# Decoder layer: attention, FP8-rounded cross product, gated FFN and routed experts

A Trainium2 kernel in raw Bass, and a series of changes to it. Each change is traced through the code, then its result is given.

The first block normalises the input, splits weights and activations into high and low parts for three-pass matmuls, and rounds the context in `ctx_quantise`. The second block rounds the activations in `quantise`, multiplies them with the context, normalises again, and runs the gated feed-forward with per-token expert rows gathered from `table_dram`. Rounding to four significant bits is done by adding a magnitude that the scalar engine made with `ROUND_TO_4_BITS` and taking it away again on the vector engine. Loads and stores go out from the sync engine, gathers from GpSimd, and the buffers `stage`, `scratch` and `x2_tok` are reused between steps. Within each block, counting semaphores order the producers and consumers.

## The inputs

The reference program's inputs, by name, type and shape:

~~~text
x: float32 [4, 512, 512]
ctx_2048: float32 [4, 512, 512]
mask_Bx1xS2_ff0: float32 [4, 1, 512]
L0_attn_W_in: float32 [512, 1536]
L0_attn_b_in: float32 [1536]
L0_attn_W_out: float32 [512, 512]
L0_attn_b_out: float32 [512]
L0_attn_gamma: float32 [512]
L0_attn_beta: float32 [512]
L0_ffn_W_q: float32 [512, 128]
L0_ffn_keys: float32 [2, 64, 64]
L0_ffn_down_embed: float32 [1024, 512]
L0_ffn_up_embed: float32 [1024, 512]
L0_ffn_gate_w: float32 [512, 2048]
L0_ffn_up_w: float32 [512, 2048]
L0_ffn_down_w: float32 [2048, 512]
~~~

## The kernel

This version passes the check below. Parts that the changes do not touch are left out, as marked.

~~~python
from contextlib import ExitStack
import numpy as np
import concourse.bass as bass
from concourse import mybir
F32 = mybir.dt.float32
F32R = mybir.dt.float32r
BF16 = mybir.dt.bfloat16
I32 = mybir.dt.int32
U32 = mybir.dt.uint32
ALU = mybir.AluOpType
ACT = mybir.ActivationFunctionType
AX = mybir.AxisListType
P = 128
B, S, D = 4, 512, 512
KC = D // P
NT = B * S // P
TB = S // P
ROT = D // 2
F = 2048
GF = 256
GC = GF // P
NG = F // GF
NE, NK, TOPK, DQ = 1024, 64, 8, 64
LN_EPS = 1e-5
FP8_MAX, AMAX_EPS = 448.0, 1e-12
ROUND_TO_4_BITS = 2.0 ** 20 - 2.0 ** 11
ROUND_SUBNORMAL = 1.5 * 2.0 ** 14
RING = 8
BODY = 8
C_ID, C_MIX, C_IOTA, C_TRIG = 0, P, 4 * P, 4 * P + TOPK
C_ALL = C_TRIG + TB * 2 * P
def shape_constants():
    c = np.zeros((P, C_ALL), np.float32)
    c[:, C_ID:C_ID + P] = np.eye(P)
    i = np.arange(P)
    pair = (i[:, None] // 2 == i[None, :] // 2).astype(np.float64)
    even = (i % 2 == 0)
    c[:, C_MIX:C_MIX + P] = 0.5 * pair
    c[:, C_MIX + P:C_MIX + 2 * P] = np.where(np.eye(P) > 0, 0.5, -0.5 * pair)
    c[:, C_MIX + 2 * P:C_MIX + 3 * P] = 0.5 * pair * np.where(even, -1.0, 1.0)[None, :]
    c[:, C_IOTA:C_IOTA + TOPK] = np.arange(TOPK)
    inv_freq = (np.float32(1.0) / np.float32(10000.0) ** (np.arange(0, ROT, 2, dtype=np.float32) / np.float32(ROT))).astype(np.float32)
    trig = c[:, C_TRIG:].reshape(P, TB, 2, P)
    for t in range(TB):
        pos = (256 * (t // 2) + 2 * np.arange(P) + t % 2).astype(np.float32)
        angle = 2.0 * (pos[:, None] * inv_freq[None, :]).astype(np.float64)
        trig[:, t, 0] = np.cos(angle)
# ... lines 48 to 50 left out
    def __init__(self, eng, sem):
        self.eng, self.sem, self.base, self.n = eng, sem, 0, 0
    def did(self, instruction):
        instruction.then_inc(self.sem, 1)
        self.n += 1
        return self.n
    def wait(self, n=None):
        self.eng.wait_ge(self.sem, self.base + (self.n if n is None else n))
def decoder_layer(nc, x, ctx, mask, w_in, b_in, w_out, b_out, gamma, beta, w_q, keys, down_embed, up_embed,
                  gate_w, up_w, down_w, consts, out):
    x2_dram = nc.dram_tensor("x2_dram", (P, NT * D), F32, kind="Internal").ap()
    table_dram = nc.dram_tensor("table_dram", (NE, 2 * D), F32, kind="Internal").ap()
# ... lines 63 to 71 left out
    with ExitStack() as whole:
        def sem(name):
            return whole.enter_context(nc.semaphore(name))
        def keep(name, shape, dt):
            return whole.enter_context(nc.sbuf_tensor(name, shape, dt))
        gu = [whole.enter_context(nc.psum_tensor(f"gu{i}", [P, 512], F32)) for i in range(4)]
        ob = [whole.enter_context(nc.psum_tensor(f"ob{i}", [P, 512], F32)) for i in range(4)]
# ... lines 79 to 105 left out
        with ExitStack() as first:
            def sb(name, shape, dt):
                return first.enter_context(nc.sbuf_tensor(name, shape, dt))
# ... lines 109 to 156 left out
            def tile(j):
                return xall[:, bass.ds(j * D, D)]
            @block.sync
            def _(sp):
                def load_x(b):
                    sp.dma_start(xall[:, b * TB * D:(b + 1) * TB * D].rearrange("p (k n) -> p k n", k=2), x_tiles[b]).then_inc(x_in[b], 16)
                def load_w(c):
                    if c >= 2:
                        sp.wait_ge(w_hi_done, c - 1)
                        sp.wait_ge(w_lo_done, c - 1)
                        sp.wait_ge(bias_mm, c - 1)
                    sp.dma_start(stage[c % 2][:, 0:3 * D], w_in_v[c]).then_inc(w_raw[c], 16)
                load_x(0)
                sp.dma_start(ident[:], consts[:, C_ID:C_ID + P]).then_inc(ident_in, 16)
                for dst, src in ((gam, gamma), (bet, beta), (b_qin, b_in[0:D])):
                    sp.dma_start(dst[:], src.rearrange("(c p) -> p c", p=P), allow_slow_non_contiguous=True).then_inc(vec_in, 16)
                sp.dma_start(b_kv[:], b_in[D:3 * D].partition_broadcast(P)).then_inc(vec_in, 16)
                sp.dma_start(half_bo[:], b_out.partition_broadcast(P)).then_inc(vec_in, 16)
                for c in range(KC):
                    load_w(c)
# ... lines 177 to 181 left out
                sp.wait_ge(bias_mm, 3)
                sp.dma_start(stage[0][:].rearrange("p (c n) -> p c n", c=KC), w_out_v).then_inc(wo_raw, 16)
                load_x(2)
                load_x(3)
                def load_ctx(b, n):
                    sp.dma_start(stage[1][:].rearrange("p (c n) -> p c n", c=KC), ctx_v[:, bass.ds(b, 1)].squeeze(1)).then_inc(c_in, 16)
                sp.wait_ge(w_hi_done, 4)
                sp.wait_ge(w_lo_done, 4)
# ... lines 190 to 196 left out
                with sp.Fori(1, B) as b:
                    sp.wait_ge(c_quant, b)
                    load_ctx(b, B + b)
                sp.dma_start(table_dram[:, 0:D], down_embed).then_inc(table_in, 16)
                sp.dma_start(table_dram[:, D:2 * D], up_embed).then_inc(table_in, 16)
            @block.gpsimd
            def _(pool):
# ... lines 204 to 207 left out
                def x_rstd(b):
                    pool.wait_ge(var_ready, b + 1)
                    nc.gpsimd.tensor_tensor(rstd[:, b * TB:(b + 1) * TB], var_eps[:, b * TB:(b + 1) * TB], neg_half[:, 0:TB], ALU.pow).then_inc(rstd_ready, 1)
                x_rstd(0)
                def add_bias(b, tiles):
                    for i in tiles:
                        pool.wait_ge(xhat_done, TB * b + i + 1)
                        nc.gpsimd.tensor_tensor(tile(TB * b + i), tile(TB * b + i), half_bo[:], ALU.add).then_inc(xb_done, 1)
                def batch(b, later, more):
                    for i in range(TB):
# ... lines 218 to 239 left out
                per = TB
                with pool.Fori(1, B - 1) as b:
                    own.base, own.n = loop_base + per * (b - 1), 0
                    batch(b, True, True)
                    assert own.n == per
                own.base, own.n = loop_base + per * (B - 2), 0
                batch(B - 1, True, False)
            @block.scalar
            def _(act):
                def high_w(c):
                    act.wait_ge(w_raw[c], 16)
                    nc.scalar.activation(w_hi[:, c, :], stage[c % 2][:, 0:3 * D], ACT.Copy, scale=gam[:, c:c + 1]).then_inc(w_hi_done, 1)
                def high_wo():
                    act.wait_ge(wo_raw, 16)
                    nc.scalar.activation(wo_hi[:].rearrange("p c n -> p (c n)"), stage[0][:], ACT.Copy).then_inc(wo_hi_done, 1)
                def ctx_scale(b):
                    act.wait_ge(c_in, 16 * (B + b + 1))
                    act.wait_ge(scale_done, 1)
                    act.wait_ge(wo_lo_done, 1)
                    nc.scalar.activation(stage[1][:], stage[1][:], ACT.Copy, scale=scale_c[:, 0:1]).then_inc(c_scaled, 1)
                    act.wait_ge(c_scaled, b + 1)
                    nc.scalar.activation(stage[0][:].bitcast(BF16)[:, 0:KC * D], stage[1][:], ACT.Abs, scale=ROUND_TO_4_BITS).then_inc(c_y, 1)
                def high(b, i):
                    act.wait_ge(xt_mm, TB * b + i + 1)
                    nc.scalar.activation(xn_hi[:, :, i * P:(i + 1) * P], ob[i % 2][:].rearrange("p (c t) -> p c t", c=KC), ACT.Copy).then_inc(hi_done, 1)
                def batch(b, later, more):
                    for i in range(TB):
                        act.wait_ge(kv_out, TB * b + i + 1)
                        if later or i >= 2:
                            act.wait_ge(wgt_ready, TB * b + i - 1)
                        for which in range(2):
                            if later or i or which:
                                act.wait_ge(sq_done, 2 * (TB * b + i) + which)
                            nc.scalar.activation(junk[:], kv[:, i % 2, which], ACT.Square, accum_out=norm2[:, i % 2, which:which + 1]).then_inc(sq_done, 1)
                        if i == 1:
                            if later:
                                ctx_scale(b - 1)
                            else:
                                high_wo()
                    def query(c):
                        act.wait_ge(qt_mm, KC * b + c + 1)
                        if later:
                            act.wait_ge(ylo_done, KC * (b - 1) + c + 1)
                        nc.scalar.activation(qT[:, c], ob[2 + c % 2][:], ACT.Identity, bias=b_q[:, c:c + 1]).then_inc(qt_out, 1)
                    def high_y(c):
                        act.wait_ge(qt_out, KC * b + c + 1)
                        if c == 0:
                            act.wait_ge(amul_done, b + 1)
                            if later:
                                act.wait_ge(att_mm, TB * b)
                        nc.scalar.activation(y_hi[:, c], qT[:, c], ACT.Copy, scale=amul[:, c:c + 1]).then_inc(yhi_done, 1)
                    for c in range(KC - 1):
                        query(c)
# ... lines 293 to 315 left out
            def _(dve):
                own = Steps(dve, s_steps)
                def carry():
                    nc.vector.tensor_copy(carrier[:], neg_half[0:1, 0:1])
# ... lines 320 to 334 left out
                def x_stats(b):
                    dve.wait_ge(x_in[b], 16)
                    stats(lambda i: tile(b * TB + i), stat6, lambda i: mv[:, b * TB + i], TB, False)
                    nc.vector.tensor_scalar(var_eps[:, b * TB:(b + 1) * TB], mv[:, b * TB:(b + 1) * TB, 1], LN_EPS, None, ALU.add).then_inc(var_ready, 1)
                def w_split(c):
                    dve.wait_ge(w_raw[c], 16)
                    dve.wait_ge(w_hi_done, c + 1)
                    nc.vector.scalar_tensor_tensor(w_lo[:, c, :], stage[c % 2][:, 0:3 * D], gam[:, c:c + 1], w_hi[:, c, :].bitcast(F32), ALU.mult, ALU.subtract).then_inc(w_lo_done, 1)
                def biases():
                    dve.wait_ge(bias_mm, KC)
                    own.did(nc.vector.tensor_tensor(b_kv[:, 0:D], gu[2][:], b_kv[:, 0:D], ALU.add))
                    own.did(nc.vector.tensor_tensor(b_kv[:, D:2 * D], gu[3][:], b_kv[:, D:2 * D], ALU.add))
                    own.wait()
                    nc.vector.tensor_tensor(b_q[:], ob[2][:, 0:KC], b_qin[:], ALU.add).then_inc(bias_done, 1)
                def wo_split():
                    dve.wait_ge(wo_hi_done, 1)
                    nc.vector.tensor_tensor(wo_lo[:].rearrange("p c n -> p (c n)"), stage[0][:], wo_hi[:].rearrange("p c n -> p (c n)").bitcast(F32), ALU.subtract).then_inc(wo_lo_done, 1)
                def ctx_amax(b):
                    dve.wait_ge(c_in, 16 * (b + 1))
                    nc.vector.tensor_reduce(amax_c[:, b:b + 1], stage[1][:], AX.X, ALU.max, apply_absolute_value=True).then_inc(c_amax, 1)
                def ctx_quantise(b):
                    dve.wait_ge(c_y, b + 1)
                    own.did(nc.vector.scalar_tensor_tensor(stage[1][:], stage[0][:].bitcast(BF16)[:, 0:KC * D], ROUND_SUBNORMAL, stage[1][:], ALU.max, ALU.add))
                    own.wait()
                    nc.vector.scalar_tensor_tensor(ctx_q[:, bass.ds(b * KC * D, KC * D)], stage[0][:].bitcast(BF16)[:, 0:KC * D], ROUND_SUBNORMAL, stage[1][:], ALU.max, ALU.subtract).then_inc(c_quant, 1)
                def largest(amax):
                    own.did(nc.vector.tensor_reduce(amax1[:, 0:1], amax, AX.X, ALU.max))
                    own.wait()
                    nc.vector.tensor_copy(amax1[:, 1:2], amax1[:, 0:1]).then_inc(amax_t, 1)
                def scale_row(k):
                    dve.wait_ge(amax_b, 2 * k + 1)
                    own.did(nc.vector.tensor_reduce(arow[0:1, 0:1], ob[1][0:1, 0:P], AX.X, ALU.max))
                    own.wait()
                    own.did(nc.vector.tensor_scalar(arow[0:1, 1:2], arow[0:1, 0:1], AMAX_EPS, None, ALU.max))
                    own.wait()
                    own.did(nc.vector.reciprocal(arow[0:1, 2:3], arow[0:1, 1:2]))
                    own.wait()
                    nc.vector.tensor_scalar(arow[0:1, 0:1], arow[0:1, 2:3], FP8_MAX, None, ALU.mult).then_inc(arow_done, 1)
                def scale_all(dst, k):
                    dve.wait_ge(amax_b, 2 * k + 2)
                    nc.vector.tensor_copy(dst[:], ob[1][:, 0:2]).then_inc(scale_done, 1)
                def finish_x1(b):
                    dve.wait_ge(rstd2_ready, b + 1)
                    for i in range(TB):
                        own.did(nc.vector.tensor_scalar(tile(TB * b + i), tile(TB * b + i), mv2[:, i, 0:1], rstd2[:, i:i + 1], ALU.subtract, ALU.mult))
                        own.wait()
                        nc.vector.tensor_reduce(amax_x[:, bass.ds(TB * b + i, 1)], tile(TB * b + i), AX.X, ALU.max, apply_absolute_value=True).then_inc(x1_done, 1)
                def normalise(b, i, later):
                    j = TB * b + i
                    if later or i >= 2:
                        dve.wait_ge(xt_mm, j - 1)
                    nc.vector.tensor_scalar(xhat[:, i % 2], tile(j), mv[:, bass.ds(j, 1), 0], rstd[:, bass.ds(j, 1)], ALU.subtract, ALU.mult).then_inc(xhat_done, 1)
                def low(b, i):
                    dve.wait_ge(hi_done, TB * b + i + 1)
                    nc.vector.tensor_tensor(xn_lo[:, :, i * P:(i + 1) * P], ob[i % 2][:].rearrange("p (c t) -> p c t", c=KC),
                                            xn_hi[:, :, i * P:(i + 1) * P].bitcast(F32), ALU.subtract).then_inc(lo_done, 1)
                def products(b, i, later):
                    j = TB * b + i
# ... lines 393 to 398 left out
                    nc.vector.tensor_tensor(k_t, gu[2 * (i % 2)][:], b_kv[:, 0:D], ALU.add)
                    nc.vector.tensor_tensor(v_t, gu[2 * (i % 2) + 1][:], b_kv[:, D:2 * D], ALU.add).then_inc(kv_out, 1)
                    dve.wait_ge(kv_out, j + 1)
                    if later or i:
# ... lines 403 to 411 left out
                def residual(b, i):
                    dve.wait_ge(att_mm, TB * b + i + 1)
                    dve.wait_ge(xb_done, TB * b + i + 1)
                    nc.vector.scalar_tensor_tensor(tile(TB * b + i), tile(TB * b + i), 2.0, ob[2 + i % 2][:], ALU.mult, ALU.add).then_inc(z_done, 1)
                def batch(b, later, more):
                    if later:
# ... lines 418 to 435 left out
                    dve.wait_ge(mix_mm, b + 1)
                    nc.vector.tensor_scalar(amul[:], gu[0][:, 0:KC], 0.5, 0.5, ALU.mult, ALU.add).then_inc(amul_done, 1)
                    for c in range(KC):
                        dve.wait_ge(yhi_done, KC * b + c + 1)
                        if c == 0:
                            dve.wait_ge(amul_done, b + 1)
                        nc.vector.scalar_tensor_tensor(y_lo[:, c], qT[:, c], amul[:, c:c + 1], y_hi[:, c].bitcast(F32), ALU.mult, ALU.subtract).then_inc(ylo_done, 1)
                    for pair in range(2):
                        if more:
# ... lines 445 to 459 left out
                    stats(lambda i: tile(TB * b + i), stat6, lambda i: mv2[:, i], TB, later and more)
                    nc.vector.tensor_scalar(var2[:], mv2[:, :, 1], LN_EPS, None, ALU.add).then_inc(var2_ready, 1)
                x_stats(0)
                dve.wait_ge(rstd_ready, 1)
# ... lines 464 to 499 left out
                def three(dst, lhs_hi, lhs_lo, rhs_hi, rhs_lo, start, stop):
                    nc.tensor.matmul(dst, lhs_hi, rhs_hi, start=start, stop=False)
                    nc.tensor.matmul(dst, lhs_hi, rhs_lo, start=False, stop=False)
                    return nc.tensor.matmul(dst, lhs_lo, rhs_hi, start=False, stop=stop)
                def gather_largest(k):
                    pe.wait_ge(amax_t, k + 1)
                    nc.tensor.transpose(ob[1][0:1, 0:P], amax1[:, 0:1], ident[:]).then_inc(amax_b, 1)
                def spread(k):
                    pe.wait_ge(arow_done, k + 1)
                    nc.tensor.matmul(ob[1][:, 0:2], ones_row[:], arow[0:1, 0:2], start=True, stop=True).then_inc(amax_b, 1)
                def transposes(b, i):
                    pe.wait_ge(xhat_done, TB * b + i + 1)
                    if i >= 2:
                        pe.wait_ge(lo_done, TB * b + i - 1)
                    for c in range(KC):
                        last = nc.tensor.transpose(ob[i % 2][:, c * P:(c + 1) * P], xhat[:, i % 2, c * P:(c + 1) * P], ident[:])
                    last.then_inc(xt_mm, 1)
# ... lines 517 to 533 left out
                    def token_sums(i):
                        pe.wait_ge(prod_done, TB * b + i + 1)
                        pe.wait_ge(wgt_ready, TB * b + i + 1)
                        for c in range(8):
                            last = nc.tensor.matmul(ob[0][:, c:c + 1], prod[:, i % 2, c * P:(c + 1) * P], wgt[:, i % 2], start=(i == 0 and c == 0), stop=(i == TB - 1 and c == 7), skip_group_check=True)
                        last.then_inc(asum_mm, 1)
                    def query(c):
                        if c >= 2:
                            pe.wait_ge(qt_out, KC * b + c - 1)
                        elif later:
                            pe.wait_ge(z_done, TB * b)
                        for k in range(KC):
                            last = three(ob[2 + c % 2][:], w_hi[:, k, c * P:(c + 1) * P], w_lo[:, k, c * P:(c + 1) * P], xn_hi[:, k], xn_lo[:, k], k == 0, k == KC - 1)
                        last.then_inc(qt_mm, 1)
# ... lines 548 to 609 left out
        with ExitStack() as second:
            def sb(name, shape, dt):
                return second.enter_context(nc.sbuf_tensor(name, shape, dt))
# ... lines 613 to 619 left out
            mid = [sb(f"mid{c}", [P, 512], F32) for c in range(GC)]
            h_hi = sb("h_hi", [P, GC, 512], F32R)
            h_lo = sb("h_lo", [P, GC, 512], F32R)
            scratch = sb("scratch", [P, 4 * 2 * D], F32)
            x2_tok = [sb(f"x2_tok{i}", [P, D], F32) for i in range(2)]
            last_row = sb("last_row", [P, 2 * D], F32)
            carrier = sb("carrier2", [1, TOPK], F32)
            junk2 = sb("junk2", [P, D], BF16)
            key_sb = sb("key_sb", [P, 2, 2, NK], F32)
            route8 = sb("route8", [P, TB, 2, TOPK], F32)
            route_i = sb("route_i", [P, TB, 2, TOPK], U32)
            best = sb("best", [P, NT, TOPK], F32)
            pick = sb("pick", [P, NT, TOPK], F32)
            prob = sb("prob", [P, NT, TOPK + 1], F32)
            pick_i = sb("pick_i", [P, NT, TOPK], I32)
            row_i = [sb(f"row_i{i}", [P, TOPK], I32) for i in range(2)]
            denom = sb("denom", [P, NT], F32)
            dots = sb("dots", [P, 2, TOPK + 1], F32)
            gates = sb("gates", [P, 2, TOPK + 1], F32)
            coef = sb("coef", [P, 2, TOPK + 1], F32)
            y_q = [scratch[:, i * D:(i + 1) * D] for i in range(TB)]
            m_q = [half[:, i * D:(i + 1) * D] for half in (scratch[:, 7 * D:8 * D].bitcast(BF16), x2_tok[0][:].bitcast(BF16)) for i in range(2)]
            x_q = scratch[:, 4 * D:6 * D].bitcast(BF16).rearrange("p (t c n) -> p t c n", t=TB, c=KC)
            mask_row = scratch[:, 6 * D:7 * D]
            ctx_f32 = ctx_q[:].bitcast(F32)
            qT = ctx_f32[:, 0:NT * P]
            routing = ctx_f32[:, NT * P:2 * NT * P].rearrange("p (b k s h n) -> p b k s h n", b=B, k=2, s=2, h=2)
            pairs = scratch[:, 0:TB * NK].rearrange("p (t a b) -> p t a b", t=TB, a=TOPK)
            chosen = scratch[:, TB * NK:2 * TB * NK].rearrange("p (t a b) -> p t a b", t=TB, a=TOPK)
            at_u = scratch[:, 2 * TB * NK:2 * TB * NK + 3 * TB * TOPK].bitcast(U32).rearrange("p (w t a) -> p w t a", w=3, t=TB)
            at_f = scratch[:, 3 * TB * NK:3 * TB * NK + 2 * TB * TOPK].rearrange("p (w t a) -> p w t a", w=2, t=TB)
            sel_f = scratch[:, 4 * TB * NK:4 * TB * NK + 4 * TB * TOPK].rearrange("p (w t a) -> p w t a", w=4, t=TB)
            rows = [ctx_f32[:, k * 2 * D:(k + 1) * 2 * D] for k in range(4)] + [scratch[:, k * 2 * D:(k + 1) * 2 * D] for k in range(4)]
            mask_in, w_in_s, key_in, x2_out, row_in, x2_in = sem("mask_in"), [sem("w_in0"), sem("w_in1")], sem("key_in"), [sem(f"x2_out{b}") for b in range(B)], sem("row_in"), [sem("x2_in0"), sem("x2_in1")]
            y_scaled, y_done, q_done, xm_done, cross_mm, z2_done, v3_ready, r3_ready, x2_done, x2t_mm, h2_done, l2_done = (
                sem(n) for n in ("y_scaled", "y_done", "q_done", "xm_done", "cross_mm", "z2_done", "v3_ready", "r3_ready", "x2_done", "x2t_mm", "h2_done", "l2_done"))
            whi_done, wlo_done = sem("whi_done"), sem("wlo_done")
            gate_mm, up_mm, silu_done, mid_done, hhi_done, hlo_done, down_mm, acc_done = (
                sem(n) for n in ("gate_mm", "up_mm", "silu_done", "mid_done", "hhi_done", "hlo_done", "down_mm", "acc_done"))
            query_mm, query_out, route_mm, route_out, soft_in, exp_done = (sem(n) for n in ("query_mm", "query_out", "route_mm", "route_out", "soft_in", "exp_done"))
            idx_ready, row_got, dot_done, gate_done, coef_done, pick_done = sem("idx_ready"), [sem(f"row_got{k}") for k in range(TOPK)], sem("dot_done"), sem("gate_done"), sem("coef_done"), sem("pick_done")
            key_zero, rows_clear, carried = sem("key_zero"), sem("rows_clear"), sem("carried")
            var_out, rstd_out, y_out, stored = sem("var_out"), sem("rstd_out"), sem("y_out"), sem("stored")
            block = second.enter_context(nc.Block())
            def tile(j):
                return xall[:, bass.ds(j * D, D)]
            def load_index(g, r):
                return 3 * g + r + 1 if not isinstance(g, int) or g else r
            LOOP_TILES, LAST_TILES, LAST_UNITS = 6, NT - 2 * 6, 6
            def slots(tiles, n):
                order = [(t, k) for t in range(tiles) for k in range(TOPK + 1)]
                return [order[len(order) * s // n:len(order) * (s + 1) // n] for s in range(n)]
            LOOP_SLOTS = slots(LOOP_TILES, GC * BODY)
            LAST_SLOTS = slots(LAST_TILES, GC * LAST_UNITS) + [[]] * (GC * (BODY - LAST_UNITS))
            ROWS_EARLY, ROWS_LATE = (0, 1, 6, 7), (2, 3, 4, 5)
            @block.sync
            def _(sp):
                loads = [0]
                def load(m, g, r):
                    if not isinstance(m, int) or m >= 2:
                        sp.wait_ge(whi_done, m - 1)
                        sp.wait_ge(wlo_done, m - 1)
                    half, done = w_stage[loads[0] % 2], w_in_s[loads[0] % 2]
                    loads[0] += 1
                    if r == 3:
                        sp.dma_start(half[:, 0:KC * P].rearrange("p (c n) -> p c n", c=KC), w_q_v).then_inc(done, 16)
                    elif r == 2:
                        sp.dma_start(half[:].rearrange("p (c n) -> p c n", c=GC), down_v[:, bass.ds(g, 1)].squeeze(1)).then_inc(done, 16)
                    else:
                        sp.dma_start(half[:].rearrange("p (c n) -> p c n", c=KC), (gate_v, up_v)[r][:, :, bass.ds(g * GF, GF)]).then_inc(done, 16)
                def load_mask(b):
                    if b:
                        sp.wait_ge(xm_done, TB * b)
                    sp.dma_start(mask_row, mask[b, 0].partition_broadcast(P)).then_inc(mask_in, 16)
                def store_x2(b):
                    sp.wait_ge(x2_done, TB * (b + 1))
                    sp.dma_start(x2_dram[:, b * TB * D:(b + 1) * TB * D], xall[:, b * TB * D:(b + 1) * TB * D]).then_inc(x2_out[b], 16)
                def load_x2(t, par):
                    if not isinstance(t, int) or t >= 2:
                        sp.wait_ge(dot_done, (TOPK + 1) * (t - 1))
                    sp.dma_start(x2_tok[par][:], x2_dram[:, bass.ds(t * D, D)]).then_inc(x2_in[par], 16)
                load_mask(0)
                load(0, 0, 0)
                load(1, 0, 1)
                sp.wait_ge(key_zero, 1)
                for half in range(2):
                    for s in range(2):
                        sp.dma_start(key_sb[half * DQ:(half + 1) * DQ, s, half], keys[s]).then_inc(key_in, 16)
                sp.wait_ge(table_in, 32)
                sp.dma_start(last_row[:], table_dram[NE - 1].partition_broadcast(P)).then_inc(row_in, 16)
                load(2, 0, 2)
                load(3, 0, 3)
                load_mask(1)
                store_x2(0)
                load(4, 1, 0)
                load_mask(2)
                store_x2(1)
                load(5, 1, 1)
                load_mask(3)
                store_x2(2)
                load(6, 1, 2)
                store_x2(3)
                for b in range(B):
                    sp.wait_ge(x2_out[b], 16)
                load_x2(0, 0)
                load_x2(1, 1)
                for r in range(3):
                    load(load_index(2, r), 2, r)
                def body(gg, tiles, t0, last):
                    queue = [("w", g, r) for g in range(1 if last else 2) for r in range(3)]
                    more = [t for t in range(tiles) if not last or t + 2 < tiles]
                    while queue or more:
                        if queue:
                            _, g, r = queue.pop(0)
                            load(load_index(2 * gg + 1 + g, r), 2 * gg + 1 + g, r)
                        if more:
                            t = more.pop(0)
                            load_x2(t0 + t + 2, t % 2)
                start = loads[0]
                with sp.Fori(1, 3) as gg:
                    body(gg, LOOP_TILES, (gg - 1) * LOOP_TILES, False)
                assert (loads[0] - start) % 2 == 0
                body(3, LAST_TILES, 2 * LOOP_TILES, True)
                for b in range(B):
                    for k in range(2):
                        sp.wait_ge(y_out, TB * b + 2 * k + 2)
# ... lines 746 to 748 left out
            def parts(g_set, r):
                return (gate_s[g_set], up_s[g_set], down_s[g_set], wq_s)[r]
            def flat(ap, r):
                return ap.rearrange("p c n -> p (c n)") if r == 3 else ap[:].rearrange("p c n -> p (c n)")
            def stage_of(r, slot):
                return w_stage[slot][:, 0:KC * P] if r == 3 else w_stage[slot][:]
            def slot_parity(ahead, r):
                return (3 * (1 + ahead) + r + 1) % 2
            @block.gpsimd
            def _(pool):
                own = Steps(pool, s_psteps)
                own.base, own.n = 0, TB * B
                def low_w(m, g_set, r, slot):
                    pool.wait_ge(whi_done, m + 1)
                    hi, lo = parts(g_set, r)
                    nc.gpsimd.tensor_tensor(flat(lo, r), stage_of(r, slot), flat(hi, r).bitcast(F32), ALU.subtract).then_inc(wlo_done, 1)
                def low_h(n, c):
                    pool.wait_ge(hhi_done, GC * n + c + 1)
                    nc.gpsimd.tensor_tensor(h_lo[:, c], mid[c][:], h_hi[:, c].bitcast(F32), ALU.subtract).then_inc(hlo_done, 1)
                def add_mask(b):
                    pool.wait_ge(mask_in, 16 * (b + 1))
                    for i in range(TB):
                        pool.wait_ge(x1t_mm, TB * b + i + 1)
                        nc.gpsimd.tensor_tensor(tile(TB * b + i), tile(TB * b + i), mask_row, ALU.add).then_inc(xm_done, 1)
                def power(b):
                    pool.wait_ge(v3_ready, b + 1)
                    if b:
                        pool.wait_ge(x2_done, TB * b)
                    nc.gpsimd.tensor_tensor(rstd2[:], var2[:], neg_half[:, 0:TB], ALU.pow).then_inc(r3_ready, 1)
                def gather(t, k, par):
                    if k == 0:
                        pool.wait_ge(idx_ready, t + 1)
                    if not isinstance(t, int) or t >= 1:
                        pool.wait_ge(pick_done, (TOPK + 1) * (t - 1) + k + 1)
                        pool.wait_ge(carried, TOPK * t + k)
                    nc.gpsimd.tensor_tensor(carrier[0:1, k:k + 1], neg_half[0:1, 0:1], neg_half[0:1, 0:1], ALU.mult).then_inc(carried, 1)
                    nc.gpsimd.indirect_dma_start(rows[k], None, table_dram[:, :], bass.IndirectOffsetOnAxis(ap=row_i[par][:, k:k + 1], axis=0),
                                                 bounds_check=NE - 1, oob_is_err=False).then_inc(row_got[k], 16)
                def gather_first(i):
                    pool.wait_ge(rows_clear, i + 1)
                    gather(0, (ROWS_EARLY + ROWS_LATE)[i], 0)
# ... lines 790 to 829 left out
                def final_power(b):
                    pool.wait_ge(var_out, b + 1)
                    if b:
                        pool.wait_ge(y_out, TB * b)
                    nc.gpsimd.tensor_tensor(rstd2[:], var2[:], neg_half[:, 0:TB], ALU.pow).then_inc(rstd_out, 1)
                def follow(picks, t0, last):
                    for t, k in picks:
                        if k < TOPK and not (last and t == LAST_TILES - 1):
                            gather(t0 + t + 1, k, (t + 1) % 2)
# ... lines 839 to 843 left out
            def _(act):
# ... lines 845 to 855 left out
                def w_count(m, slot):
                    return 8 * (m - slot) + 16
                def scaled(b):
                    for i in range(TB):
                        j = TB * b + i
                        act.wait_ge(x1t_mm, j + 1)
                        if j >= TB:
                            act.wait_ge(q_done, j - TB + 1)
                        nc.scalar.activation(y_q[i], gu[i][:], ACT.Copy, scale=scale_x[:, 0:1]).then_inc(y_scaled, 1)
                        act.wait_ge(y_scaled, j + 1)
                        nc.scalar.activation(m_q[i], y_q[i], ACT.Abs, scale=ROUND_TO_4_BITS).then_inc(y_done, 1)
                def high_x2(b):
                    for i in range(TB):
                        j = TB * b + i
                        act.wait_ge(x2t_mm, j + 1)
                        nc.scalar.activation(x2_hi[:, :, j * P:(j + 1) * P], gu[i][:].rearrange("p (c t) -> p c t", c=KC), ACT.Copy).then_inc(h2_done, 1)
# ... lines 872 to 880 left out
                def expert(t, t_par, k):
                    pos = (TOPK + 1) * t + k
                    act.wait_ge(dot_done, pos + 1)
                    nc.scalar.activation(gates[:, t_par, k:k + 1], dots[:, t_par, k:k + 1], ACT.Silu).then_inc(gate_done, 1)
                    act.wait_ge(gate_done, pos + 1)
                    nc.scalar.activation(coef[:, t_par, k:k + 1], gates[:, t_par, k:k + 1], ACT.Copy, scale=prob[:, bass.ds(t, 1), k]).then_inc(coef_done, 1)
                scaled(0)
                high_w(0, 0, 0, 0, 0)
# ... lines 889 to 910 left out
                def clear_row(k):
                    nc.scalar.activation(rows[k], neg_half[:, 0:1].broadcast_to([P, 2 * D]), ACT.Copy, scale=0.0).then_inc(rows_clear, 1)
                for n in range(TB, BODY):
                    unit(n, 0)
# ... lines 915 to 937 left out
            def _(dve):
                own = Steps(dve, s_steps)
                own.base, own.n = 0, first_steps[0]
                def quantise(b, tiles):
                    for i in tiles:
# ... lines 943 to 948 left out
                        own.wait()
                        nc.vector.scalar_tensor_tensor(x_q[:, i].rearrange("p c n -> p (c n)"), m, ROUND_SUBNORMAL, y, ALU.max, ALU.subtract).then_inc(q_done, 1)
                def residual(b, tiles):
                    for i in tiles:
                        j = TB * b + i
                        dve.wait_ge(cross_mm, j + 1)
                        dve.wait_ge(xm_done, j + 1)
                        nc.vector.scalar_tensor_tensor(tile(j), ob[i][:], unscale[:], tile(j), ALU.mult, ALU.add).then_inc(z2_done, 1)
                        dve.wait_ge(z2_done, j + 1)
                        own.did(nc.vector.bn_stats(stat6[:, i], tile(j)))
                def variance(ready):
                    own.wait()
                    for i in range(TB):
                        own.did(nc.vector.bn_aggr(mv2[:, i], stat6[:, i]))
                    own.wait()
                    nc.vector.tensor_scalar(var2[:], mv2[:, :, 1], LN_EPS, None, ALU.add).then_inc(ready, 1)
                def norm_stats(src, ready):
                    for i in range(TB):
                        own.did(nc.vector.bn_stats(stat6[:, i], src(i)))
                    variance(ready)
                def normalise(b, have, done):
                    dve.wait_ge(have, b + 1)
                    for i in range(TB):
                        nc.vector.tensor_scalar(tile(TB * b + i), tile(TB * b + i), mv2[:, i, 0:1], rstd2[:, i:i + 1], ALU.subtract, ALU.mult).then_inc(done, 1)
                def low_x2(b):
                    for i in range(TB):
                        j = TB * b + i
                        dve.wait_ge(h2_done, j + 1)
                        nc.vector.tensor_tensor(x2_lo[:, :, j * P:(j + 1) * P], gu[i][:].rearrange("p (c t) -> p c t", c=KC), x2_hi[:, :, j * P:(j + 1) * P].bitcast(F32), ALU.subtract).then_inc(l2_done, 1)
                def middle(n, c):
                    dve.wait_ge(silu_done, GC * n + c + 1)
                    dve.wait_ge(up_mm, GC * n + c + 1)
                    nc.vector.tensor_tensor(mid[c][:], gu[2 * c + 1][:], mid[c][:], ALU.mult).then_inc(mid_done, 1)
                def accumulate(n, tb, first=False):
                    if first:
                        dve.wait_ge(x2_out[tb], 16)
                    else:
                        own.wait()
                    for i in range(TB):
                        dve.wait_ge(down_mm, TB * n + i + 1)
                        nc.vector.tensor_tensor(tile(TB * tb + i), ob[i][:], tile(TB * tb + i), ALU.add).then_inc(acc_done, 1)
                def route(g):
                    ts = slice(TB * g, TB * g + TB)
# ... lines 992 to 1028 left out
                def copy_rows(t, par):
                    nc.vector.tensor_copy(row_i[par][:], pick_i[:, bass.ds(t, 1)].squeeze(1)).then_inc(idx_ready, 1)
                def probabilities():
                    own.wait()
# ... lines 1033 to 1061 left out
                def x2_count(t, par):
                    return 8 * (t - par) + 16
                def add_expert(t, body_t, k):
                    pos = (TOPK + 1) * t + k
                    dve.wait_ge(coef_done, pos + 1)
                    row = rows[k] if k < TOPK else last_row[:]
                    if not isinstance(t, int) or t or k:
                        dve.wait_ge(pick_done, pos)
                    nc.vector.scalar_tensor_tensor(tile(t), row[:, D:2 * D], coef[:, body_t % 2, k:k + 1], tile(t), ALU.mult, ALU.add).then_inc(pick_done, 1)
                def experts(picks, t0, last):
                    for a, (t, k) in enumerate(picks):
                        dot(t0 + t, t, k, last)
                        if a:
                            add_expert(t0 + picks[a - 1][0], *picks[a - 1])
                    if picks:
                        add_expert(t0 + picks[-1][0], *picks[-1])
# ... lines 1078 to 1115 left out
                own.wait()
                dve.wait_ge(row_in, 16)
                def body(gg, plan, t0, last):
                    for n in range(BODY):
# ... lines 1120 to 1125 left out
                        for i in range(TB):
                            dve.wait_ge(down_mm, TB * (unit - 1) + i + 1)
                            nc.vector.tensor_tensor(tile(TB * tb + i), ob[i][:], tile(TB * tb + i), ALU.add).then_inc(acc_done, 1)
                        if last and n > TB:
                            dve.wait_ge(acc_done, TB * unit)
# ... lines 1131 to 1136 left out
                def picks_before(plan, t0, s):
                    return (TOPK + 1) * t0 + sum(len(p) for p in plan[:s])
# ... lines 1139 to 1143 left out
                for i in range(TB):
                    dve.wait_ge(down_mm, TB * last_unit + i + 1)
                    nc.vector.tensor_tensor(tile(TB * (B - 1) + i), ob[i][:], tile(TB * (B - 1) + i), ALU.add).then_inc(acc_done, 1)
                    dve.wait_ge(acc_done, TB * last_unit + i + 1)
                    own.did(nc.vector.bn_stats(stat6[:, i], tile(TB * (B - 1) + i)))
# ... lines 1149 to 1152 left out
                def three(dst, lhs, rhs, start, stop):
                    nc.tensor.matmul(dst, lhs[0], rhs[0], start=start, stop=False)
                    nc.tensor.matmul(dst, lhs[0], rhs[1], start=False, stop=False)
                    return nc.tensor.matmul(dst, lhs[1], rhs[0], start=False, stop=stop)
# ... lines 1157 to 1165 left out
                def cross(b, free):
                    for i in range(TB):
                        free(i)
                        pe.wait_ge(q_done, TB * b + i + 1)
                        for c in range(KC):
                            last = nc.tensor.matmul(ob[i][:], x_q[:, i, c], ctx_q[:, (b * KC + c) * D:(b * KC + c + 1) * D], start=(c == 0), stop=(c == KC - 1))
                        last.then_inc(cross_mm, 1)
# ... lines 1173 to 1195 left out
                def freed(count, base):
                    return lambda i: pe.wait_ge(count, base + i + 1)
                def freed_pair(count, base):
                    return lambda i: pe.wait_ge(count, base + i // 2 + 1)
                def nothing(i):
                    pass
# ... lines 1202 to 1268 left out
_INS = ["x", "ctx_2048", "mask_Bx1xS2_ff0", "L0_attn_W_in", "L0_attn_b_in", "L0_attn_W_out", "L0_attn_b_out", "L0_attn_gamma",
        "L0_attn_beta", "L0_ffn_W_q", "L0_ffn_keys", "L0_ffn_down_embed", "L0_ffn_up_embed", "L0_ffn_gate_w", "L0_ffn_up_w", "L0_ffn_down_w"]
def kernel(**inputs):
# ... lines 1272 to 1277 left out
    for name in _INS:
        a = _np.ascontiguousarray(inputs[name])
        arrays[f"in_{name}"] = a
        args.append(nc.dram_tensor(f"in_{name}", a.shape, _mybir.dt.from_np(a.dtype), kind="ExternalInput").ap())
    arrays["shape_constants"] = shape_constants()
    args.append(nc.dram_tensor("shape_constants", (P, C_ALL), F32, kind="ExternalInput").ap())
    args.append(nc.dram_tensor("out_0", (B, S, D), F32, kind="ExternalOutput").ap())
# ... lines 1285 to 1288 left out
~~~

## The check

Each version is built for the chip and then run in the instruction-level simulator with its race detector on. The run must end, and the outputs must be finite and agree with the reference within bounds. A version can fail by a data race (a PSUM bank conflict among them), a semaphore race, a deadlock, NaN or inf, wrong values, a read of memory that it has not written, or a refusal by the build. The simulator fills memory that was never written with NaN and refuses most reads of bytes that still belong to an earlier tile.

## Change 1, to the kernel above

~~~diff
--- before.py
+++ after.py
@@ -23,7 +23,7 @@
 NE, NK, TOPK, DQ = 1024, 64, 8, 64
 LN_EPS = 1e-5
 FP8_MAX, AMAX_EPS = 448.0, 1e-12
-ROUND_TO_4_BITS = 2.0 ** 20 - 2.0 ** 11
+ROUND_TO_4_BITS = 2.0 ** 20
 ROUND_SUBNORMAL = 1.5 * 2.0 ** 14
 RING = 8
 BODY = 8
@@ -258,7 +258,7 @@
                     act.wait_ge(wo_lo_done, 1)
                     nc.scalar.activation(stage[1][:], stage[1][:], ACT.Copy, scale=scale_c[:, 0:1]).then_inc(c_scaled, 1)
                     act.wait_ge(c_scaled, b + 1)
-                    nc.scalar.activation(stage[0][:].bitcast(BF16)[:, 0:KC * D], stage[1][:], ACT.Abs, scale=ROUND_TO_4_BITS).then_inc(c_y, 1)
+                    nc.scalar.activation(stage[0][:], stage[1][:], ACT.Abs, scale=ROUND_TO_4_BITS).then_inc(c_y, 1)
                 def high(b, i):
                     act.wait_ge(xt_mm, TB * b + i + 1)
                     nc.scalar.activation(xn_hi[:, :, i * P:(i + 1) * P], ob[i % 2][:].rearrange("p (c t) -> p c t", c=KC), ACT.Copy).then_inc(hi_done, 1)
@@ -354,9 +354,9 @@
                     nc.vector.tensor_reduce(amax_c[:, b:b + 1], stage[1][:], AX.X, ALU.max, apply_absolute_value=True).then_inc(c_amax, 1)
                 def ctx_quantise(b):
                     dve.wait_ge(c_y, b + 1)
-                    own.did(nc.vector.scalar_tensor_tensor(stage[1][:], stage[0][:].bitcast(BF16)[:, 0:KC * D], ROUND_SUBNORMAL, stage[1][:], ALU.max, ALU.add))
-                    own.wait()
-                    nc.vector.scalar_tensor_tensor(ctx_q[:, bass.ds(b * KC * D, KC * D)], stage[0][:].bitcast(BF16)[:, 0:KC * D], ROUND_SUBNORMAL, stage[1][:], ALU.max, ALU.subtract).then_inc(c_quant, 1)
+                    own.did(nc.vector.scalar_tensor_tensor(stage[1][:], stage[0][:], ROUND_SUBNORMAL, stage[1][:], ALU.max, ALU.add))
+                    own.wait()
+                    nc.vector.scalar_tensor_tensor(ctx_q[:, bass.ds(b * KC * D, KC * D)], stage[0][:], ROUND_SUBNORMAL, stage[1][:], ALU.max, ALU.subtract).then_inc(c_quant, 1)
                 def largest(amax):
                     own.did(nc.vector.tensor_reduce(amax1[:, 0:1], amax, AX.X, ALU.max))
                     own.wait()
@@ -705,8 +705,6 @@
                 for half in range(2):
                     for s in range(2):
                         sp.dma_start(key_sb[half * DQ:(half + 1) * DQ, s, half], keys[s]).then_inc(key_in, 16)
-                sp.wait_ge(table_in, 32)
-                sp.dma_start(last_row[:], table_dram[NE - 1].partition_broadcast(P)).then_inc(row_in, 16)
                 load(2, 0, 2)
                 load(3, 0, 3)
                 load_mask(1)
@@ -721,6 +719,8 @@
                 store_x2(3)
                 for b in range(B):
                     sp.wait_ge(x2_out[b], 16)
+                sp.wait_ge(table_in, 32)
+                sp.dma_start(last_row[:], table_dram[NE - 1].partition_broadcast(P)).then_inc(row_in, 16)
                 load_x2(0, 0)
                 load_x2(1, 1)
                 for r in range(3):
~~~

The change sets `ROUND_TO_4_BITS` to 2^20, keeps the context magnitudes as fp32 across all of `stage[0]`, and issues the `last_row` load after the `x2_out` waits. Two things are to be checked: whether 2^20 still gives the right rounding step with the bf16 magnitudes in `m_q`, and whether nothing else needs the upper half of `stage[0]` while `ctx_scale` and `ctx_quantise` use it.

`ctx_quantise` prints the rounding pair: `ALU.max, ALU.add` adds y to the magnitude, and `ALU.max, ALU.subtract` takes the sum away from it. `quantise` ends with the same subtraction. For |y| in [2^e, 2^(e+1)), a magnitude in [2^(e+20), 2^(e+21)) has fp32 spacing 2^(e-3), which is four significant bits. In bf16, |y|·2^20 leaves that binade only from |y| = 2^(e+1)(1 - 2^-9) up, where it becomes 2^(e+21). Such a y lies within 2^(e-8) of 2^(e+1), so spacing 2^(e-2) and spacing 2^(e-3) both return 2^(e+1), the correct value.

`stage[0]` earlier holds weight slices and then the output weight, whose last reader is `wo_split`, itself behind `wo_hi_done`. `ctx_scale` waits `act.wait_ge(wo_lo_done, 1)`. For b ≥ 1 it needs `c_in` at 16·(B+b+1), and the load completing that count is issued after `sp.wait_ge(c_quant, b)`. `c_quant` follows both reads of `stage[0]`, because `own.wait()` separates them. All 2048 fp32 columns are free, and scaling by 2^20 keeps each context value's own mantissa. The `last_row` load moves behind the `x2_out` waits that `load_x2(0, 0)` already followed, and the vector engine waits for `row_in` ahead of `body`.

Verdict: it passes the check.

Result: the version passed the check.

## Change 2, on top of change 1

~~~diff
--- before.py
+++ after.py
@@ -638,7 +638,7 @@
             gates = sb("gates", [P, 2, TOPK + 1], F32)
             coef = sb("coef", [P, 2, TOPK + 1], F32)
             y_q = [scratch[:, i * D:(i + 1) * D] for i in range(TB)]
-            m_q = [half[:, i * D:(i + 1) * D] for half in (scratch[:, 7 * D:8 * D].bitcast(BF16), x2_tok[0][:].bitcast(BF16)) for i in range(2)]
+            m_q = [scratch[:, 7 * D:8 * D], x2_tok[0][:], x2_tok[1][:], last_row[:, 0:D]]
             x_q = scratch[:, 4 * D:6 * D].bitcast(BF16).rearrange("p (t c n) -> p t c n", t=TB, c=KC)
             mask_row = scratch[:, 6 * D:7 * D]
             ctx_f32 = ctx_q[:].bitcast(F32)
~~~

The change makes the four `m_q` buffers fp32, placing them in `scratch[:, 7 * D:8 * D]`, both `x2_tok` tiles and the first half of `last_row`. Two things are to be checked: whether the loads into `x2_tok` and `last_row` start only after `quantise` has last read `m_q`, and whether fp32 magnitudes scaled by 2^20 give `quantise` the right rounding step.

`scaled` writes `m_q[i]`, and for j ≥ 4 it first waits `act.wait_ge(q_done, j - TB + 1)`, so each of the four buffers is rewritten only after its own reader. The last read of a tile carries the `q_done` increment, 16 in all. `cross` waits for `q_done`, `residual` waits for `cross_mm`, and `normalise` works on the tile that `residual` wrote. `store_x2(3)` waits for `x2_done` at 16, hence for every `quantise` read. The sync engine then waits for all four `x2_out` before it issues `last_row`, `load_x2(0, 0)` and `load_x2(1, 1)`. No load meets a live magnitude.

Scaling by 2^20 is exact, so the magnitude keeps y's mantissa in binade e+20, with spacing 2^(e-3). A halfway y has five significant bits, so its magnitude ends in zeros, is an even multiple of the spacing, and the half goes to even. Below 1.5·2^-6 `ROUND_SUBNORMAL` sets spacing 2^-9. Only eight positive mantissas of 2^23, at the very top of a binade, carry the sum over and land one step off, which the bounds absorb.

Verdict: it passes the check.

Result: the version passed the check.

## Change 3, to the kernel above

~~~diff
--- before.py
+++ after.py
@@ -23,7 +23,7 @@
 NE, NK, TOPK, DQ = 1024, 64, 8, 64
 LN_EPS = 1e-5
 FP8_MAX, AMAX_EPS = 448.0, 1e-12
-ROUND_TO_4_BITS = 2.0 ** 20 - 2.0 ** 11
+ROUND_TO_4_BITS = 2.0 ** 20
 ROUND_SUBNORMAL = 1.5 * 2.0 ** 14
 RING = 8
 BODY = 8
~~~

The change sets `ROUND_TO_4_BITS` to 2^20, while both the context and the `m_q` magnitudes stay bf16. Two things are to be checked: whether values whose bf16 magnitude rounds up to the next power of two still quantise to the right number, and whether values near the smallest normal still get the right step from the maximum with `ROUND_SUBNORMAL`.

Both magnitudes are bf16, with eight significant bits, and the `ALU.max, ALU.add` and `ALU.max, ALU.subtract` pair rounds y to the fp32 spacing at the sum. For |y| in [2^e, 2^(e+1)) the wanted spacing is 2^(e-3), given by a magnitude in [2^(e+20), 2^(e+21)). From |y| = 2^(e+1)(1 - 2^-9) up, bf16 rounds |y|·2^20 to 2^(e+21). A positive y then meets spacing 2^(e-2) and a negative one 2^(e-3). Since |y| is within 2^(e-8) of 2^(e+1), both give 2^(e+1), as four-bit rounding does. At the other end, a negative y with magnitude 2^(e+20) meets spacing 2^(e-4) and returns 2^e.

`ROUND_SUBNORMAL` is 1.5·2^14, whose spacing is 2^-9. At |y| = 2^-6 the magnitude is 2^14, so the maximum takes the constant, and it does so up to 1.5·2^-6. From there to 2^-5 the magnitude lies in the same binade, with the same spacing, until the round-up already covered. The constant is 1.5·2^23 spacings and a bf16 magnitude ends in 16 zero bits, so halves go to even throughout.

Verdict: it passes the check.

Result: the version passed the check.

## Change 4, on top of change 2

~~~diff
--- before.py
+++ after.py
@@ -23,7 +23,7 @@
 NE, NK, TOPK, DQ = 1024, 64, 8, 64
 LN_EPS = 1e-5
 FP8_MAX, AMAX_EPS = 448.0, 1e-12
-ROUND_TO_4_BITS = 2.0 ** 20
+ROUND_TO_4_BITS = 2.0 ** 20 - 2.0 ** 11
 ROUND_SUBNORMAL = 1.5 * 2.0 ** 14
 RING = 8
 BODY = 8
~~~

The change sets `ROUND_TO_4_BITS` to 2^20 - 2^11, with the magnitudes in `stage[0]` and `m_q` held as fp32. Two things are to be checked: whether values just above a power of two, whose fp32 magnitude falls in the binade below, still quantise to the right number, and whether values halfway between two steps still round to even in `ctx_quantise` and `quantise`.

The constant is 2^20·(1 - 2^-9), so an fp32 magnitude falls below 2^(e+20) for |y| from 2^e up to 2^e/(1 - 2^-9), less than 2^(e-8) above 2^e. There it has spacing 2^(e-4) in place of 2^(e-3). Such a y is nearer to 2^e than half of either spacing, so the `ALU.add` and `ALU.subtract` pair returns 2^e, which four-bit rounding also gives. Where a positive y lifts the sum across 2^(e+20), the spacing there is 2^(e-3). That concerns at most eight of a binade's 2^23 mantissas, whose magnitudes lie an even number of steps of 2^(e-4) below 2^(e+20), so they return 2^e as well. At the top, |y| times the constant stays under 2^(e+21)(1 - 2^-9), so the sum never crosses.

A halfway value is k·2^(e-4) with k odd, 17 to 31. Its magnitude is k·(2^9 - 1)·2^(e+7): 14 bits, exact in fp32, and at or above 2^(e+20). It is a multiple of 2^10 spacings of 2^(e-3), hence even, so adding the half rounds to even. `ROUND_SUBNORMAL` is 1.5·2^23 spacings of 2^-9, also even. This holds for `stage[0]` and `m_q` alike.

Verdict: it passes the check.

Result: the version passed the check.

## Change 5, on top of change 1

~~~diff
--- before.py
+++ after.py
@@ -23,7 +23,7 @@
 NE, NK, TOPK, DQ = 1024, 64, 8, 64
 LN_EPS = 1e-5
 FP8_MAX, AMAX_EPS = 448.0, 1e-12
-ROUND_TO_4_BITS = 2.0 ** 20
+ROUND_TO_4_BITS = 2.0 ** 20 - 2.0 ** 11
 ROUND_SUBNORMAL = 1.5 * 2.0 ** 14
 RING = 8
 BODY = 8
@@ -705,6 +705,8 @@
                 for half in range(2):
                     for s in range(2):
                         sp.dma_start(key_sb[half * DQ:(half + 1) * DQ, s, half], keys[s]).then_inc(key_in, 16)
+                sp.wait_ge(table_in, 32)
+                sp.dma_start(last_row[:], table_dram[NE - 1].partition_broadcast(P)).then_inc(row_in, 16)
                 load(2, 0, 2)
                 load(3, 0, 3)
                 load_mask(1)
@@ -719,8 +721,6 @@
                 store_x2(3)
                 for b in range(B):
                     sp.wait_ge(x2_out[b], 16)
-                sp.wait_ge(table_in, 32)
-                sp.dma_start(last_row[:], table_dram[NE - 1].partition_broadcast(P)).then_inc(row_in, 16)
                 load_x2(0, 0)
                 load_x2(1, 1)
                 for r in range(3):
~~~

The change sets `ROUND_TO_4_BITS` back to 2^20 - 2^11 and moves the `last_row` load back before `load(2, 0, 2)`, leaving the context magnitudes fp32. Two things are to be checked: whether nothing else writes `last_row` between that load and its last read, and whether the fp32 magnitudes in `stage[0]` give `ctx_quantise` the right rounding step under this constant.

`last_row` is written by one DMA, issued after `sp.wait_ge(table_in, 32)`. The two table loads add 16 each, so both halves of row `NE - 1` are in `table_dram`. In the version it starts from, `m_q` lies in `scratch[:, 7 * D:8 * D]` and `x2_tok[0]` as bf16, so the scalar engine's `scaled` never writes `last_row`. The single load raises `row_in` to 16, `dve.wait_ge(row_in, 16)` stands ahead of `body`, and `add_expert` reads `last_row[:]` for the ninth entry. The row stays as loaded.

In `stage[0]` the magnitude is |y|·2^20·(1 - 2^-9) in fp32. From 2^e/(1 - 2^-9) up to 2^(e+1) it lies in binade e+20, with spacing 2^(e-3). Just above 2^e it has spacing 2^(e-4), but y is within 2^(e-8) of 2^e, so 2^e still results. A halfway value k·2^(e-4) has the magnitude k·(2^9 - 1)·2^(e+7), exact and even, so it rounds to even. For the bf16 `m_q`, the same constant stays below the halfway point to 2^(e+21), and at |y| = 2^e its tie goes to 2^(e+20).

Verdict: it passes the check.

Result: the version passed the check.
